# A change to a kernel

A Trainium2 kernel in Tile for eight cores. Each change is traced through the code before it is run; then its result is given, and at the end why.

## The inputs

From the reference program:

~~~python
kernel_name = 'mk_conv_attn_hybrid_d2_conv_nchw512_r4_6087c5'
~~~

The reference program's inputs, by name, type and shape, before any split over the cores:

~~~text
x: bfloat16 [32, 128, 32, 32]
L0_conv_gn_w: bfloat16 [128]
L0_conv_gn_b: bfloat16 [128]
L0_conv_qkv_w: bfloat16 [384, 128]
L0_conv_qkv_b: bfloat16 [384]
L0_conv_proj_w: bfloat16 [128, 128]
L0_conv_proj_b: bfloat16 [128]
L1_attn_in_proj_w: bfloat16 [384, 128]
L1_attn_in_proj_b: bfloat16 [384]
L1_attn_out_w: bfloat16 [128, 128]
L1_attn_out_b: bfloat16 [128]
L1_attn_ln1_g: bfloat16 [128]
L1_attn_ln1_b: bfloat16 [128]
L1_attn_w1: bfloat16 [512, 128]
L1_attn_b1: bfloat16 [512]
L1_attn_w2: bfloat16 [128, 512]
L1_attn_b2: bfloat16 [128]
L1_attn_ln2_g: bfloat16 [128]
L1_attn_ln2_b: bfloat16 [128]
L1_ffn_kernel: bfloat16 [128, 128]
L1_ffn_bias: bfloat16 [128]
L1_ffn_input_scale: bfloat16 [1]
L1_ffn_kernel_scale: bfloat16 [1]
L1_ffn_output_grad_scale: bfloat16 [1]
~~~

## The kernel

This version passes the check below.

~~~python
import numpy as np
import ml_dtypes
from concourse import mybir
import concourse.bass as bass
from concourse.kernels.custom_comms.mesh import tile_mesh_allgather_device
from concourse.libnrt import ArmIdentity, get_dma_mask_from_physical
F32 = mybir.dt.float32
BF = mybir.dt.bfloat16
U16 = mybir.dt.uint16
I32 = mybir.dt.int32
A = mybir.AluOpType
AF = mybir.ActivationFunctionType
ET = mybir.EngineType
AX = mybir.AxisListType
NB = 4
CH = 512
def input_shard_spec():
    return {"x": (("core_a", "core_b", "hbm"), None, None, None)}
GAP = 2
LIVE = 8
PACE = 3
HEAD = 18
LAM = 1.0
HOLD = 1200
ALT = 100
HALVED = set()
PIECES3 = [(NB - 1, 0, 512), (NB - 1, 512, 1024)]
WARM = (8, 2, 2, 0)
RC_MAX = 1e25
RC_MIN = 1e-25
def _const_arrays():
    bf = ml_dtypes.bfloat16
    ident = np.eye(128, dtype=np.float32)
    cen = ident - 1.0 / 128
    sel = np.zeros((128, 2, 32), np.float32)
    for s in range(2):
        sel[:, s, 16 * s:16 * s + 16] = 1.0 / 128
    sc = np.zeros((128, 8), np.float32)
    for g in range(8):
        sc[16 * g, g] = 1.0
    cb = np.concatenate([ident, cen, sel.reshape(128, 64), sc], axis=1).astype(bf)
    grp = np.kron(np.eye(32), np.full((4, 4), 0.25)).astype(np.float32)
    c = np.arange(128)
    me = (((c >> 4) & 1) == 0).astype(np.float32)
    cf = np.concatenate([grp, me[:, None], 1 - me[:, None]], axis=1).astype(np.float32)
    return cb, cf
class Model:
    def __init__(self):
        self.e = {"pe": 0.0, "act": 0.0, "dve": 0.0, "pool": 0.0}
        self.t = 0.0
        self.out = 0.0
        self.slots = {"G": [0.0] * 8}
        self.used = []
        self.pool = True
    def begin(self, t):
        self.t = self.out = t
        self.used = []
    def slot(self, kind):
        q = self.slots[kind]
        f = q.pop(0)
        f = f if f < 1e11 else self.e["pe"] + 900
        q.append(1e12)
        self.e["pe"] = max(self.e["pe"], f)
        self.used.append((kind, q, len(q) - 1))
    def pe(self, cost):
        self.e["pe"] = max(self.e["pe"], self.t) + cost
    def op(self, eng, cost, after="pe"):
        t0 = max(self.t, self.e["pe"] + 170) if after == "pe" else self.out
        self.e[eng] = max(self.e[eng], t0) + cost
        self.out = max(self.out, self.e[eng] + 60)
    def fin(self, eng, cost):
        return max(self.e[eng], max(self.t, self.e["pe"] + 170)) + cost
    def end(self):
        self.out = max(self.out, self.e["pe"])
        for k, q in self.slots.items():
            for i, v in enumerate(q):
                if v == 1e12:
                    q[i] = self.out
        return self.out
def kernel(tc, ins, outs):
    nc = tc.nc
    out = outs[0]
    PS = bass.MemoryType.PSUM
    arms = {ArmIdentity(k, n=128).logical: ArmIdentity(k, n=128) for k in range(128)}
    cb_np, cf_np = _const_arrays()
    cb_d = nc.inline_tensor(cb_np, name="cst_bf")
    cf_d = nc.inline_tensor(cf_np, name="cst_f")
    M = Model()
    from contextlib import ExitStack
    with ExitStack() as es:
        P = lambda name, bufs, **k: es.enter_context(tc.tile_pool(name=name, bufs=bufs, **k))
        wp = P("wp", 1)
        bigp = P("big", 3)
        sl = P("sl", 1)
        class Sel:
            def __init__(self, pool):
                self.pool = pool
            def tile(self, shape, dt, tag, name, **k):
                if not safe[0]:
                    return self.pool.tile(shape, dt, tag=tag, name=name, **k)
                tag = {"zsq1": "zsq", "zsq2": "zsq", "zsq3": "zsq", "zsq4": "zsq", "z2": "z", "z3": "z", "z4": "z",
                       "aT": "zsq", "y": "q", "qE512": "zsq", "Pn": "hh", "sd": "hh", "y2": "On", "t2": "u", "yq": "k", "qw512": "xh"}.get(tag, tag)
                return sl.tile(shape, dt, tag="s" + tag, name="s" + name)
        safe = [False]
        big = Sel(bigp)
        wk = Sel(P("wk", 2))
        sm = Sel(P("sm", 4))
        psG = P("psG", 8, space=PS)
        V, S, T, GP = nc.vector, nc.scalar, nc.tensor, nc.gpsimd
        def G(shape=(128, 512), dt=F32):
            M.slot("G")
            return psG.tile(list(shape), dt, tag="G", name="g")
        def mm(o, l, r, start=True, stop=True):
            n = 1
            for d in r.shape[1:]:
                n *= d
            M.pe(max(25, n * 0.515))
            T.matmul(o, l, r, start=start, stop=stop)
        def tr(o, i):
            M.pe(66)
            T.transpose(o, i, ident)
        def evac(o, p, bias=None, relu=False):
            n = 1
            for d in o.shape[1:]:
                n *= d
            ca, cd = 50 + .83 * n + (94 if bias is not None else 0), 64 + 1.04 * n + (60 if bias is not None else 0)
            if M.fin("act", ca) <= M.fin("dve", cd):
                M.op("act", ca)
                if bias is None:
                    S.copy(o, p)
                else:
                    S.activation(o, p, AF.Relu if relu else AF.Identity, bias=bias)
            else:
                M.op("dve", cd)
                if bias is None:
                    V.tensor_copy(o, p)
                elif relu:
                    V.tensor_scalar(o, p, bias, 0.0, A.add, A.max)
                else:
                    V.tensor_scalar(o, p, bias, None, A.add)
        def tt(o, a, b, op):
            w = o.shape[-1] / 512
            fp = max(M.e["pool"], M.out) + 50 + 1060 * w
            fd = max(M.e["dve"], M.out) + (1 + LAM) * (60 + 300 * w)
            if fp < fd and M.pool and not safe[0]:
                M.op("pool", 50 + 1060 * w, "out")
                GP.tensor_tensor(o, a, b, op)
            else:
                M.op("dve", 60 + 300 * w, "out")
                V.tensor_tensor(o, a, b, op)
        def evac_sq(z, zsq, p, bias):
            w = z.shape[-1] / 512
            cd, ca, cs, cp = 120 + 540 * w, 144 + 427 * w, 60 + 300 * w, 50 + 1060 * w
            d0, a0 = M.fin("dve", cd), M.fin("act", ca)
            z0 = min(a0, d0) + 60
            zc = ca if a0 <= d0 else cd
            both = max(a0, d0) + LAM * (ca + cd)
            sdve = max(M.e["dve"] if a0 <= d0 else d0, z0) + cs + LAM * (zc + cs)
            spool = max(M.e["pool"], z0) + cp + LAM * zc if M.pool else 1e15
            if safe[0] or both < min(sdve, spool):
                M.op("dve", cd)
                V.tensor_scalar(z, p, bias, None, A.add)
                M.op("act", ca)
                S.activation(zsq, p, AF.Square, bias=bias)
            else:
                evac(z, p, bias)
                if spool < sdve:
                    M.op("pool", cp, "out")
                    GP.tensor_tensor(zsq, z, z, A.mult)
                else:
                    M.op("dve", cs, "out")
                    V.tensor_tensor(zsq, z, z, A.mult)
        S.preload_act_table_set("natural_log_exp_and_others")
        xs = [wp.tile([128, 1024], BF, name=f"xs{b}") for b in range(NB)]
        cb = wp.tile([128, 328], BF, name="cb")
        cf = wp.tile([128, 130], F32, name="cf")
        wqkv = wp.tile([128, 3, 128], BF, name="wqkv")
        rowsg = wp.tile([2, 128], BF, name="rowsg")
        dm = wp.tile([128, 512], BF, name="dm")
        tc.keep_in_program_order(V.memset(dm[:], 0.0))
        rows0 = wp.tile([4, 128], BF, name="rows0")
        rows1 = wp.tile([14, 128], BF, name="rows1")
        wpr = wp.tile([128, 128], BF, name="wpr")
        xv = [ins["x"][b].rearrange("c h w -> c (h w)") for b in range(NB)]
        nc.sync.dma_start(out=xs[0][:, 0:512], in_=xv[0][:, 0:512])
        nc.scalar.dma_start(out=xs[0][:, 512:1024], in_=xv[0][:, 512:1024])
        nc.sync.dma_start(out=wqkv[:], in_=ins["L0_conv_qkv_w"].rearrange("(t o) c -> o t c", t=3))
        nc.sync.dma_start(out=cf[:], in_=cf_d[:])
        nc.scalar.dma_start(out=cb[:], in_=cb_d[:])
        tc.keep_in_program_order(nc.gpsimd.dma_start(out=rowsg[0:1, :], in_=ins["L0_conv_gn_w"].rearrange("(t c) -> t c", t=1)))
        nc.gpsimd.dma_start(out=rowsg[1:2, :], in_=ins["L0_conv_gn_b"].rearrange("(t c) -> t c", t=1))
        nc.sync.dma_start(out=wpr[:], in_=ins["L0_conv_proj_w"][:, :])
        ri = {"L0_conv_gn_w": 0, "L0_conv_gn_b": 1}
        def load_rows(tile, src, engs):
            r0 = 0
            for i, (nm, n) in enumerate(src):
                ri[nm] = r0
                engs[i % len(engs)].dma_start(out=tile[r0:r0 + n, :], in_=ins[nm].rearrange("(t c) -> t c", t=n))
                r0 += n
        load_rows(rows0, [("L0_conv_qkv_b", 3), ("L0_conv_proj_b", 1)], [nc.scalar])
        nc.sync.dma_start(out=xs[1][:], in_=xv[1])
        win = wp.tile([128, 3, 128], BF, name="win")
        wo = wp.tile([128, 128], BF, name="wo")
        w1 = wp.tile([128, 4, 128], BF, name="w1")
        w2 = wp.tile([128, 512], BF, name="w2")
        wf = wp.tile([128, 128], BF, name="wf")
        scb = wp.tile([128, 2], BF, name="scb")
        nc.sync.dma_start(out=win[:], in_=ins["L1_attn_in_proj_w"].rearrange("(t o) c -> o t c", t=3))
        load_rows(rows1, [("L1_attn_in_proj_b", 3), ("L1_attn_out_b", 1), ("L1_attn_ln1_g", 1), ("L1_attn_ln1_b", 1),
                          ("L1_attn_b1", 4), ("L1_attn_b2", 1), ("L1_attn_ln2_g", 1), ("L1_attn_ln2_b", 1), ("L1_ffn_bias", 1)],
                  [nc.gpsimd, nc.sync])
        nc.sync.dma_start(out=wo[:], in_=ins["L1_attn_out_w"][:, :])
        nc.sync.dma_start(out=w1[:], in_=ins["L1_attn_w1"].rearrange("(t o) c -> o t c", t=4))
        nc.sync.dma_start(out=w2[:], in_=ins["L1_attn_w2"][:, :])
        nc.sync.dma_start(out=wf[:], in_=ins["L1_ffn_kernel"][:, :])
        nc.gpsimd.dma_start(out=scb[:, 0:1], in_=ins["L1_ffn_input_scale"].rearrange("(a b) -> a b", a=1).to_broadcast([128, 1]))
        nc.gpsimd.dma_start(out=scb[:, 1:2], in_=ins["L1_ffn_kernel_scale"].rearrange("(a b) -> a b", a=1).to_broadcast([128, 1]))
        for b in range(2, NB):
            nc.sync.dma_start(out=xs[b][:], in_=xv[b])
        ident = cb[:, 0:128]
        cen = cb[:, 128:256]
        grp = cf[:, 0:128]
        me, mo = cf[:, 128:129], cf[:, 129:130]
        def sel(s):
            return cb[:, 256 + 32 * s:288 + 32 * s]
        ones = wp.tile([128, 1], BF, name="ones")
        V.memset(ones[:], 1.0)
        epsc = wp.tile([128, 1], F32, name="epsc")
        V.memset(epsc[:], 1e-5)
        sel8 = wp.tile([128, 8, 128], BF, name="sel8")
        rcall = wp.tile([128, 2 * NB, 36], F32, name="rcall")
        cols = {}
        def columns(rows, key):
            n = rows.shape[0]
            pc = G((128, n), BF)
            tc.keep_in_program_order(T.transpose(pc[:], rows[:], cb[0:n, 0:n]))
            colb = wp.tile([128, n], BF, name="colb" + key)
            colf = wp.tile([128, n], F32, name="colf" + key)
            tc.keep_in_program_order(V.tensor_copy(colf[:], pc[:]))
            if key != "g":
                V.tensor_copy(colb[:], pc[:])
            cols[key] = (colb, colf)
        def ck(nm):
            return "g" if "_gn_" in nm else "0" if nm.startswith("L0") else "1"
        def cB(nm, k=0, n=1):
            return cols[ck(nm)][0][:, ri[nm] + k:ri[nm] + k + n]
        def cF(nm, k=0, n=1):
            return cols[ck(nm)][1][:, ri[nm] + k:ri[nm] + k + n]
        scale0 = 128.0 ** -0.5
        W = {}
        gnst = [None] * NB
        def gnstats(b):
            st = sm.tile([128, 12], F32, tag="st", name="st")
            tc.keep_in_program_order(V.bn_stats(st[:, 0:6], xs[b][:, 0:512]))
            tc.keep_in_program_order(V.bn_stats(st[:, 6:12], xs[b][:, 512:1024]))
            mv = sm.tile([128, 2], F32, tag="mv", name="mv")
            V.bn_aggr(mv[:], st[:])
            V.scalar_tensor_tensor(mv[:, 1:2], mv[:, 0:1], mv[:, 0:1], mv[:, 1:2], A.mult, A.add)
            M.op("dve", 1450, "out")
            gnst[b] = mv
        gnc = [None] * NB
        gpr = [None] * NB
        vts = [None] * NB
        pts = {}
        def gn(b):
            mv = gnst[b]
            pm = G((128, 2))
            mm(pm[:], grp, mv[:])
            gm = sm.tile([128, 2], F32, tag="gm", name="gm")
            V.tensor_copy(gm[:], pm[:])
            ng = sm.tile([128, 1], F32, tag="ng", name="ng")
            V.scalar_tensor_tensor(ng[:], gm[:, 0:1], gm[:, 0:1], gm[:, 1:2], A.mult, A.subtract)
            M.op("dve", 200)
            rl = sm.tile([128, 1], F32, tag="rl", name="rl")
            S.activation(rl[:], ng[:], AF.Ln, bias=epsc[:], scale=-1.0)
            S.activation(rl[:], rl[:], AF.Exp, scale=-0.5)
            M.op("act", 340, "out")
            gw = cF("L0_conv_gn_w")
            mw = sm.tile([128, 1], F32, tag="mw", name="mw")
            V.tensor_scalar(mw[:], gm[:, 0:1], gw, -1.0, A.mult, A.mult)
            bbb = sm.tile([128, 1], BF, tag="bbb", name="bbb")
            V.tensor_scalar(bbb[:], mw[:], rl[:], cF("L0_conv_gn_b"), A.mult, A.add)
            L = sm.tile([128, 128], BF, tag="L", name="L")
            V.tensor_scalar(L[:], W["g0f"][:], rl[:], gw, A.mult, A.mult)
            asc = sm.tile([128, 1], F32, tag="asc", name="asc")
            V.tensor_scalar(asc[:], rl[:], W["gws"][:], None, A.mult)
            M.op("dve", 800, "out")
            yield
            g = big.tile([128, 1024], BF, tag="gp", name="gp")
            ps = [G(), G()]
            pb = G((128, 2))
            mm(pb[:, 0:1], W["g0b"][:], bbb[:])
            mm(ps[0][:], L[:], xs[b][:, 0:512])
            mm(pb[:, 1:2], W["r0b"][:], bbb[:])
            mm(ps[1][:], L[:], xs[b][:, 512:1024])
            be = sm.tile([128, 1], F32, tag="be", name="be")
            V.tensor_scalar(be[:], pb[:, 0:1], W["bqk"][:], asc[:], A.add, A.mult)
            M.op("dve", 150)
            V.tensor_scalar(g[:, 0:512], ps[0][:], asc[:], be[:], A.mult, A.add)
            M.op("dve", 660)
            S.activation(g[:, 512:1024], ps[1][:], AF.Identity, bias=be[:], scale=asc[:])
            M.op("act", 660)
            c1 = sm.tile([128, 1], F32, tag="c1", name="c1")
            V.tensor_scalar(c1[:], pb[:, 1:2], W["c0"][:], None, A.add)
            M.op("dve", 130)
            gnc[b] = c1
            gpr[b] = g
            yield
            yield from gn_v(b, rl)
        def gn_v(b, rl):
            R = sm.tile([128, 128], BF, tag="R", name="R")
            V.tensor_scalar(R[:], W["r0f"][:], rl[:], cF("L0_conv_gn_w"), A.mult, A.mult)
            vt = big.tile([128, 8, 129], BF, tag="vt", name="vt")
            (V if safe[0] else GP).memset(vt[:, :, 128:129], 1.0)
            for h in range(2):
                p = G()
                for j in range(4):
                    m = h * 4 + j
                    mm(p[:, j * 128:(j + 1) * 128], xs[b][:, m * 128:(m + 1) * 128], R[:])
                evac(vt[:, h * 4:(h + 1) * 4, 0:128], p[:].rearrange("p (j c) -> p j c", j=4))
                if h == 0:
                    yield
            vts[b] = vt
        def start0():
            pin = tc.keep_in_program_order
            xb = xs[0]
            pd = G()
            def warm(k, n=512):
                for _ in range(k):
                    pin(T.matmul(pd[:, 0:n], dm[:, 0:128], dm[:, 0:n], start=True, stop=True))
            def pm(o, l, r):
                pin(T.matmul(o, l, r, start=True, stop=True))
            warm(WARM[0])
            st = sm.tile([128, 12], F32, tag="st", name="st")
            pin(V.bn_stats(st[:, 0:6], xb[:, 0:512]))
            pin(V.bn_stats(st[:, 6:12], xb[:, 512:1024]))
            mv = sm.tile([128, 2], F32, tag="mv", name="mv")
            pin(V.bn_aggr(mv[:], st[:]))
            pin(V.scalar_tensor_tensor(mv[:, 1:2], mv[:, 0:1], mv[:, 0:1], mv[:, 1:2], A.mult, A.add))
            pq = G((128, 128))
            pm(pq[:], wqkv[:, 0, :], wqkv[:, 1, :])
            g0f = wp.tile([128, 128], F32, name="g0f")
            g0b = wp.tile([128, 128], BF, name="g0b")
            pin(S.copy(g0f[:], pq[:]))
            pin(S.copy(g0b[:], pq[:]))
            pgr = G((128, 2))
            pm(pgr[:], grp, mv[:])
            gm = sm.tile([128, 2], F32, tag="gm", name="gm")
            pin(V.tensor_copy(gm[:], pgr[:]))
            ng = sm.tile([128, 1], F32, tag="ng", name="ng")
            pin(V.scalar_tensor_tensor(ng[:], gm[:, 0:1], gm[:, 0:1], gm[:, 1:2], A.mult, A.subtract))
            columns(rowsg, "g")
            pt = G((128, 128), BF)
            pin(T.transpose(pt[:], wpr[:], ident))
            warm(WARM[1], 256)
            wprT = wp.tile([128, 128], BF, name="wprT")
            pin(S.copy(wprT[:], pt[:]))
            rl = sm.tile([128, 1], F32, tag="rl", name="rl")
            pin(S.activation(rl[:], ng[:], AF.Ln, bias=epsc[:], scale=-1.0))
            pin(S.activation(rl[:], rl[:], AF.Exp, scale=-0.5))
            gw = cF("L0_conv_gn_w")
            mw = sm.tile([128, 1], F32, tag="mw", name="mw")
            pin(V.tensor_scalar(mw[:], gm[:, 0:1], gw, -1.0, A.mult, A.mult))
            columns(rows0, "0")
            gws = wp.tile([128, 1], F32, name="gws")
            pin(V.tensor_scalar(gws[:], gw, scale0, None, A.mult))
            pr = G((128, 128))
            pm(pr[:], wqkv[:, 2, :], wprT[:])
            warm(WARM[2], 256)
            pk = G((128, 2))
            pm(pk[:, 0:1], wqkv[:, 1, :], cB("L0_conv_qkv_b", 0))
            pm(pk[:, 1:2], wprT[:], cB("L0_conv_qkv_b", 2))
            bbb = sm.tile([128, 1], BF, tag="bbb", name="bbb")
            pin(V.tensor_scalar(bbb[:], mw[:], rl[:], cF("L0_conv_gn_b"), A.mult, A.add))
            L = sm.tile([128, 128], BF, tag="L", name="L")
            pin(V.tensor_scalar(L[:], g0f[:], rl[:], gw, A.mult, A.mult))
            bqk = wp.tile([128, 1], F32, name="bqk")
            pin(V.tensor_copy(bqk[:], pk[:, 0:1]))
            asc = sm.tile([128, 1], F32, tag="asc", name="asc")
            pin(S.activation(asc[:], rl[:], AF.Copy, scale=gws[:]))
            r0f = wp.tile([128, 128], F32, name="r0f")
            r0b = wp.tile([128, 128], BF, name="r0b")
            pin(S.copy(r0f[:], pr[:]))
            pin(S.copy(r0b[:], pr[:]))
            pb = G((128, 2))
            ps = [G((128, 256)), G((128, 256)), G()]
            pm(pb[:, 0:1], g0b[:], bbb[:])
            pm(ps[0][:], L[:], xb[:, 0:256])
            pm(ps[1][:], L[:], xb[:, 256:512])
            pm(ps[2][:], L[:], xb[:, 512:1024])
            be = sm.tile([128, 1], F32, tag="be", name="be")
            pin(V.tensor_scalar(be[:], pb[:, 0:1], bqk[:], asc[:], A.add, A.mult))
            g = big.tile([128, 1024], BF, tag="gp", name="gp")
            pin(V.tensor_scalar(g[:, 0:256], ps[0][:], asc[:], be[:], A.mult, A.add))
            pin(S.activation(g[:, 256:512], ps[1][:], AF.Identity, bias=be[:], scale=asc[:]))
            pin(V.tensor_scalar(g[:, 512:1024], ps[2][:], asc[:], be[:], A.mult, A.add))
            warm(WARM[3], 256)
            gpr[0] = g
            W.update(g0f=g0f, g0b=g0b, gws=gws, wprT=wprT, r0f=r0f, r0b=r0b, bqk=bqk)
            M.e.update(pe=7300.0, act=7700.0, dve=8300.0)
            M.slots["G"][:] = [7600.0] * 8
            M.out = 7700.0
            return pb, pk, bbb, rl
        def start0_v(pb, pk, bbb, rl):
            mm(pb[:, 1:2], W["r0b"][:], bbb[:])
            c0 = wp.tile([128, 1], F32, name="c0")
            V.tensor_scalar(c0[:], pk[:, 1:2], cF("L0_conv_proj_b"), None, A.add)
            c1 = sm.tile([128, 1], F32, tag="c1", name="c1")
            V.tensor_scalar(c1[:], pb[:, 1:2], c0[:], None, A.add)
            M.op("dve", 260)
            W["c0"] = c0
            gnc[0] = c1
            yield from gn_v(0, rl)
        def score0(b, c):
            PT = big.tile([128, 8, 512], BF, tag="PT", name="PT", bufs=3)
            pts[b, c] = PT
            if safe[0]:
                for n in range(4):
                    n0 = c * 512 + n * 128
                    ph = [G(), G()]
                    mx = sm.tile([128, 2], F32, tag="mx0", name="mx0")
                    for h in range(2):
                        mm(ph[h][:], gpr[b][:, n0:n0 + 128], xs[b][:, h * 512:(h + 1) * 512])
                        V.tensor_reduce(mx[:, h:h + 1], ph[h][:], op=A.max, axis=AX.X)
                    V.tensor_scalar(mx[:, 0:1], mx[:, 0:1], mx[:, 1:2], -1.0, A.max, A.mult)
                    Pn = wk.tile([128, 1024], BF, tag="Pn", name="Pn")
                    for h in range(2):
                        S.activation(Pn[:, h * 512:(h + 1) * 512], ph[h][:], AF.Exp, bias=mx[:, 0:1])
                    p = G((128, 8, 128), BF)
                    for m in range(8):
                        tr(p[:, m, :], Pn[:, m * 128:(m + 1) * 128])
                    V.tensor_copy(PT[:, :, n * 128:(n + 1) * 128], p[:])
                return
            for m in range(0, 8, 2):
                for h in range(2):
                    p = G()
                    mm(p[:], xs[b][:, (m + h) * 128:(m + h + 1) * 128], gpr[b][:, c * 512:(c + 1) * 512])
                    S.activation(PT[:, m + h, :], p[:], AF.Exp)
                    M.op("act", 478)
                yield
        def prep():
            GP.tensor_copy(sel8[:], cb[:, 320:328].unsqueeze(2).to_broadcast([128, 8, 128]))
            M.op("pool", 1000, "out")
            columns(rows1, "1")
            pw = G((128, 384), BF)
            for t in range(3):
                tr(pw[:, t * 128:(t + 1) * 128], win[:, t, :])
            winT = wp.tile([128, 384], BF, name="winT")
            evac(winT[:], pw[:])
            yield
            pw = G((128, 384))
            mm(pw[:], cen, winT[:])
            wq = wp.tile([128, 128], BF, name="wq")
            V.tensor_scalar(wq[:], pw[:, 0:128], 0.25, None, A.mult)
            wkv = wp.tile([128, 256], BF, name="wkv")
            evac(wkv[:], pw[:, 128:384])
            bq = wp.tile([128, 1], F32, name="bq")
            V.tensor_scalar(bq[:], cF("L1_attn_in_proj_b", 0), 0.25, None, A.mult)
            M.op("dve", 300, "out")
            yield
            pw = G((128, 512), BF)
            for t in range(4):
                tr(pw[:, t * 128:(t + 1) * 128], w1[:, t, :])
            w1T = wp.tile([128, 512], BF, name="w1T")
            evac(w1T[:], pw[:])
            pw = G((128, 128))
            mm(pw[:], wo[:], cen)
            cwo = wp.tile([128, 128], BF, name="cwo")
            evac(cwo[:], pw[:])
            yield
            w1g = wp.tile([128, 512], BF, name="w1g")
            V.tensor_scalar(w1g[:], w1T[:], cF("L1_attn_ln1_g"), None, A.mult)
            pw = G((128, 4))
            for t in range(4):
                mm(pw[:, t:t + 1], w1T[:, t * 128:(t + 1) * 128], cB("L1_attn_ln1_b"))
            b1e = wp.tile([128, 4], F32, name="b1e")
            V.tensor_tensor(b1e[:], pw[:], cF("L1_attn_b1", 0, 4), A.add)
            tmp = sm.tile([128, 1], BF, tag="tmpb", name="tmpb")
            V.tensor_scalar(tmp[:], cF("L1_attn_b2"), cF("L1_attn_ln1_b"), None, A.add)
            pw = G((128, 4))
            mm(pw[:, 0:1], cen, cB("L1_attn_out_b"), True, False)
            mm(pw[:, 0:1], cwo[:], cB("L1_attn_in_proj_b", 2), False, True)
            mm(pw[:, 1:2], cen, tmp[:])
            mm(pw[:, 2:3], cen, cB("L1_attn_ln2_b"))
            cz = wp.tile([128, 3], F32, name="cz")
            V.tensor_copy(cz[:], pw[:, 0:3])
            M.op("dve", 600)
            yield
            pw = G()
            for t in range(4):
                mm(pw[:, t * 128:(t + 1) * 128], w2[:, t * 128:(t + 1) * 128], cen)
            cw2 = wp.tile([128, 512], BF, name="cw2")
            evac(cw2[:], pw[:])
            cg1 = wp.tile([128, 128], BF, name="cg1")
            V.tensor_scalar(cg1[:], cen, cF("L1_attn_ln1_g"), None, A.mult)
            bfin = wp.tile([128, 1], F32, name="bfin")
            V.tensor_scalar(bfin[:], cF("L1_ffn_bias"), cF("L1_attn_ln2_b"), None, A.add)
            M.op("dve", 300)
            yield
            sc = wp.tile([128, 2], F32, name="sc")
            V.tensor_copy(sc[:], scb[:])
            s2 = wp.tile([128, 2], F32, name="s2")
            V.tensor_tensor(s2[:, 0:1], sc[:, 0:1], sc[:, 0:1], A.mult)
            V.tensor_scalar(s2[:, 1:2], s2[:, 0:1], 1e-5, None, A.mult)
            sin = wp.tile([128, 1], F32, name="sin")
            V.scalar_tensor_tensor(sin[:], sc[:, 0:1], -1.0, sc[:, 0:1], A.mult, A.max)
            isk = wp.tile([128, 1], F32, name="isk")
            V.reciprocal(isk[:], sc[:, 1:2])
            ky = wp.tile([128, 128], BF, name="ky")
            V.tensor_scalar(ky[:], wf[:], isk[:], None, A.mult)
            kq = wp.tile([128, 128], BF, name="kq")
            quant(kq[:], ky[:], [128, 128])
            kqs = wp.tile([128, 128], BF, name="kqs")
            V.tensor_scalar(kqs[:], kq[:], sin[:], sc[:, 1:2], A.mult, A.mult)
            M.op("dve", 1000, "out")
            W.update(wq=wq, wk=wkv[:, 0:128], wv=wkv[:, 128:256], bq=bq, cwo=cwo, cz=cz, w1g=w1g, b1e=b1e,
                     cw2=cw2, cg1=cg1, g2=cF("L1_attn_ln2_g"), bfin=bfin, s2=s2, kq=kqs)
        def quant(o, y, shape):
            E = wk.tile(shape, BF, tag="qE" + str(shape[1]), name="qE")
            V.tensor_scalar(E[:].bitcast(U16), y.bitcast(U16), 0x7F80, None, A.bitwise_and)
            V.tensor_scalar(E[:], E[:], 2.0 ** -6, 24.0, A.max, A.mult)
            M.op("dve", 410, "out")
            w_ = wk.tile(shape, BF, tag="qw" + str(shape[1]), name="qw")
            tt(w_[:], y, E[:], A.add)
            tt(w_[:], w_[:], E[:], A.subtract)
            V.tensor_scalar(o, w_[:], 448.0, -448.0, A.min, A.max)
            M.op("dve", 205, "out")
        def ln_apply(o, z, zsq, eps=None, scl=1.0, g=None):
            n = z.shape[-1]
            pv = G((128, 64))
            for s in range(2):
                for j in range(4):
                    c = (j * 128 + s * 64) if n == 512 else j * 64
                    M.pe(10)
                    T.matmul(pv[32 * j:32 * j + 32, :], sel(s), zsq[:, c:c + 64], start=s == 0, stop=s == 1)
            rs = sm.tile([128, 64], F32, tag="rs", name="rs")
            S.activation(rs[:], pv[:], AF.Ln, bias=epsc[:] if eps is None else eps, scale=scl)
            M.op("act", 200)
            rb = sm.tile([128, 64], BF, tag="rb", name="rb")
            S.activation(rb[:], rs[:], AF.Exp, scale=-0.5)
            M.op("act", 105, "out")
            yield
            pbc = G((128, n))
            for q in range(n // 64):
                mm(pbc[:, q * 64:(q + 1) * 64], sel8[:, q * 512 // n, :], rb[:])
            w = n / 512
            fa = M.fin("dve", 70 + 535 * w)
            fc = M.fin("act", 50 + 428 * w) + 60
            fb = min(max(M.e["dve"], fc) + 60 + 300 * w, max(M.e["pool"], fc) + 50 + 1060 * w)
            if fb + ALT < fa and not safe[0]:
                rbc = wk.tile([128, n], BF, tag="rbc", name="rbc")
                if g is None:
                    S.copy(rbc[:], pbc[:])
                else:
                    S.activation(rbc[:], pbc[:], AF.Copy, scale=g)
                M.op("act", 50 + 428 * w + (0 if g is None else 94))
                tt(o, z, rbc[:], A.mult)
            elif g is None:
                V.tensor_tensor(o, pbc[:], z, A.mult)
                M.op("dve", 70 + 535 * w)
            else:
                V.scalar_tensor_tensor(o, pbc[:], g, z, A.mult, A.mult)
                M.op("dve", 70 + 535 * w)
            yield
        def av0(b, c, On, rc0):
            for h in range(2):
                p = G((128, 2, 129))
                for jj in range(2):
                    n = h * 2 + jj
                    for m in range(8):
                        mm(p[:, jj, :], pts[b, c][:, m, n * 128:(n + 1) * 128], vts[b][:, m, :], m == 0, m == 7)
                rc = rc0[:, h * 2:h * 2 + 2].unsqueeze(2)
                V.reciprocal(rc, p[:, :, 128:129])
                V.tensor_tensor(On[:, h * 2:h * 2 + 2, :], p[:, :, 0:128], rc.to_broadcast([128, 2, 128]), A.mult)
                M.op("dve", 420)
                yield
        osb = [wp.tile([128, 1024], BF, name=f"osb{b}") for b in range(NB)]
        v1s = [wp.tile([128, 4, 8, 17], BF, name=f"v1_{i}") for i in range(4)]
        for v1 in v1s:
            GP.memset(v1[:, :, :, 16:17], 1.0)
        def stageC(b, c):
            tk = slice(c * CH, (c + 1) * CH)
            rc0 = rcall[:, b * 2 + c, :]
            yield from score0(b, c)
            On = wk.tile([128, 4, 128], BF, tag="On", name="On")
            yield from av0(b, c, On, rc0)
            t = wk.tile([128, CH], BF, tag="t", name="t", bufs=LIVE)
            p = G()
            on_pe = M.e["dve"] - M.e["act"] > 500
            if on_pe:
                mm(p[:], ident, xs[b][:, tk], True, False)
            for j in range(4):
                mm(p[:, j * 128:(j + 1) * 128], On[:, j, :], ident, j == 0 and not on_pe, j == 3)
            if on_pe:
                S.activation(t[:], p[:], AF.Identity, bias=gnc[b][:])
                M.op("act", 571)
            else:
                V.scalar_tensor_tensor(t[:], p[:], gnc[b][:], xs[b][:, tk], A.add, A.add)
                M.op("dve", 660)
            yield
            p = G()
            mm(p[:], cen, t[:])
            zsq = wk.tile([128, CH], BF, tag="zsq1", name="zsq")
            S.activation(zsq[:], p[:], AF.Square)
            M.op("act", 478)
            u = wk.tile([128, CH], BF, tag="u", name="u", bufs=4)
            yield
            yield from ln_apply(u[:], t[:], zsq)
            q = wk.tile([128, CH], BF, tag="q", name="q")
            p = G()
            mm(p[:], W["wq"][:], u[:])
            evac(q[:], p[:], W["bq"][:])
            k = wk.tile([128, CH], BF, tag="k", name="k")
            p = G()
            mm(p[:], W["wk"], u[:])
            evac(k[:], p[:])
            q2 = wk.tile([128, 2, CH], BF, tag="q2", name="q2")
            V.tensor_scalar(q2[:, 0, :], q[:], me, None, A.mult)
            V.tensor_scalar(q2[:, 1, :], q[:], mo, None, A.mult)
            M.op("dve", 460, "out")
            yield
            if safe[0]:
                v1 = wk.tile([128, 4, 8, 17], BF, tag="v1", name="v1")
                V.memset(v1[:, :, :, 16:17], 1.0)
            else:
                v1 = v1s[(b * 2 + c) % 4]
            p = G()
            for j in range(4):
                mm(p[:, j * 128:(j + 1) * 128], u[:, j * 128:(j + 1) * 128], W["wv"])
            evac(v1[:, :, :, 0:16], p[:].rearrange("p (b h d) -> p b h d", b=4, h=8))
            yield
            pe = wk.tile([128, 4, 256], BF, tag="pe", name="pe")
            if safe[0]:
                for r in range(4):
                    p = G((128, 256))
                    for bl in range(4):
                        for w in range(4):
                            t0 = bl * 128 + w * 32
                            for j in range(2):
                                c0_ = bl * 64 + j * 32
                                T.matmul(p[32 * w:32 * w + 32, c0_:c0_ + 32], q2[32 * r:32 * r + 32, j, t0:t0 + 32],
                                         k[32 * r:32 * r + 32, t0:t0 + 32], start=True, stop=True)
                    sv = p[:].rearrange("p (g k) -> p g k", g=8)
                    mx = sm.tile([128, 8, 1], F32, tag="mx1", name="mx1")
                    V.tensor_reduce(mx[:, :, 0], sv, op=A.max, axis=AX.X)
                    d = wk.tile([128, 8, 32], F32, tag="sd", name="sd")
                    V.tensor_tensor(d[:], sv, mx[:].to_broadcast([128, 8, 32]), A.subtract)
                    eb = wk.tile([128, 256], BF, tag="eb", name="eb")
                    S.activation(eb[:], d[:].rearrange("p g k -> p (g k)"), AF.Exp)
                    V.transpose(pe[:, r, :], eb[:])
            for rp in range(0 if safe[0] else 2):
                ph = [G((128, 256)), G((128, 256))]
                for bl in range(4):
                    for w in range(4):
                        for rr in range(2):
                            r = rp * 2 + rr
                            t0 = bl * 128 + w * 32
                            M.pe(8)
                            T.matmul(ph[rr][32 * w:32 * w + 32, bl * 64:bl * 64 + 64].rearrange("p (j q) -> p j q", j=2),
                                     k[32 * r:32 * r + 32, t0:t0 + 32], q2[32 * r:32 * r + 32, :, t0:t0 + 32],
                                     start=True, stop=True)
                for rr in range(2):
                    S.activation(pe[:, rp * 2 + rr, :], ph[rr][:], AF.Exp)
                    M.op("act", 265)
                yield
            at = wk.tile([128, 4, 128], BF, tag="at", name="at")
            for wpi in range(2):
                ph = [G((128, 8, 17)), G((128, 8, 17))]
                for h in range(8):
                    for bl in range(4):
                        for ww in range(2):
                            w = wpi * 2 + ww
                            q0 = bl * 64 + (h % 2) * 32
                            M.pe(5)
                            T.matmul(ph[ww][32 * bl:32 * bl + 32, h, :], pe[32 * w:32 * w + 32, h // 2, q0:q0 + 32],
                                     v1[32 * w:32 * w + 32, bl, h, :], start=True, stop=True)
                for ww in range(2):
                    w = wpi * 2 + ww
                    rc = rc0[:, 4 + 8 * w:12 + 8 * w].unsqueeze(2)
                    V.reciprocal(rc, ph[ww][:, :, 16:17])
                    V.tensor_tensor(at[:, w, :].rearrange("p (h d) -> p h d", h=8), ph[ww][:, :, 0:16],
                                    rc.to_broadcast([128, 8, 16]), A.mult)
                    M.op("dve", 310)
                yield
            p = G((128, 4, 128), BF)
            for w in range(4):
                tr(p[:, w, :], at[:, w, :])
            aT = wk.tile([128, CH], BF, tag="aT", name="aT")
            ao, ai = aT[:].rearrange("p (b w q) -> p w b q", b=4, w=4), p[:].rearrange("p w (b q) -> p w b q", b=4)
            if M.fin("act", 478) + ALT < M.fin("dve", 335):
                S.copy(ao, ai)
                M.op("act", 478)
            else:
                V.tensor_copy(ao, ai)
                M.op("dve", 335)
            yield
            if (b, c) in HALVED and not safe[0]:
                mid[b, c] = (u, aT, t)
            else:
                yield from tail(b, c, u, aT, t, 0, CH)
        mid = {}
        def tail(b, c, u, aT, t, lo, n):
            tk = slice(c * CH + lo, c * CH + lo + n)
            us, ts = u[:, lo:lo + n], t[:, lo:lo + n]
            h = "" if n == CH else "h"
            def tl(tag, bufs=2):
                return wk.tile([128, n], BF, tag=tag + h, name=tag, **({"bufs": bufs} if n == CH else {}))
            p = G((128, n))
            mm(p[:], cen, us, True, False)
            mm(p[:], W["cwo"][:], aT[:, lo:lo + n], False, True)
            z, zsq = tl("z2"), tl("zsq2")
            evac_sq(z[:], zsq[:], p[:], W["cz"][:, 0:1])
            xh = tl("xh", 3)
            yield
            yield from ln_apply(xh[:], z[:], zsq)
            hh = wk.tile([128, 4, n], BF, tag="hh" + h, name="hh")
            for f in range(4):
                p = G((128, n))
                mm(p[:], W["w1g"][:, f * 128:(f + 1) * 128], xh[:])
                evac(hh[:, f, :], p[:], W["b1e"][:, f:f + 1], True)
                if f % 2:
                    yield
            p = G((128, n))
            mm(p[:], W["cg1"][:], xh[:], True, False)
            for f in range(4):
                mm(p[:], W["cw2"][:, f * 128:(f + 1) * 128], hh[:, f, :], False, f == 3)
            z, zsq = tl("z3"), tl("zsq3")
            evac_sq(z[:], zsq[:], p[:], W["cz"][:, 1:2])
            y2 = tl("y2")
            yield
            yield from ln_apply(y2[:], z[:], zsq, g=W["g2"])
            t2 = tl("t2", 3)
            M.begin(M.t)
            tt(t2[:], y2[:], ts, A.add)
            yield
            p = G((128, n))
            mm(p[:], cen, t2[:])
            z, zsq = tl("z4"), tl("zsq4")
            evac_sq(z[:], zsq[:], p[:], W["cz"][:, 2:3])
            y = tl("y")
            yield
            yield from ln_apply(y[:], z[:], zsq, eps=W["s2"][:, 1:2], scl=W["s2"][:, 0:1])
            yq = tl("yq")
            M.begin(M.t)
            quant(yq[:], y[:], [128, n])
            yield
            p = G((128, n))
            mm(p[:], W["kq"][:], yq[:])
            V.scalar_tensor_tensor(osb[b][:, tk], p[:], W["bfin"][:], t2[:], A.add, A.add)
            M.op("dve", 120 + 540 * n / 512)
        recv = [nc.dram_tensor(f"recv{b}", [7, 128, 1024], BF) for b in range(NB)]
        sall = [nc.dram_tensor(f"sall{b}", [8, 128, 1024], BF) for b in range(NB)]
        recv_s = wp.tile([128, 7, 512], BF, name="recv_s")
        def rv(b, q, lo, hi):
            q = slice(0, 7) if q is None else q - 1
            return recv_s[:, q, lo - 512:hi - 512] if b == NB - 1 and lo >= 512 else recv[b][q, :, lo:hi]
        fmine = wp.tile([128, 16], BF, name="fmine")
        fall = wp.tile([128, 8, 16], BF, name="fall")
        fi = wp.tile([1, 1], I32, name="fi")
        pieces = [(b, 0, 1024) for b in range(NB - 2)] + [(NB - 2, 0, 512), (NB - 2, 512, 1024)] + PIECES3
        with tc.collective(replica_groups=[list(range(8))], shared_outs=[r[:] for r in recv] + [recv_s[:], fall[:]], sems=len(pieces) + 1) as cc:
            def send(i):
                b, lo, hi = pieces[i]
                for arm in tc.SwitchCoreId([ET.Pool, ET.SP], n=128):
                    r = arm.logical % 8
                    if r:
                        dst = arms[arm.logical - r]
                        cc.remote_dma(rv(b, r, lo, hi), osb[b][:, lo:hi], remote_sem=cc.sems[i], pid=dst.pa.pnc,
                                      routing_id=arm.pa.rid, dma_engine_mask=get_dma_mask_from_physical(arm.pa.phys, dst.pa.phys))
                    else:
                        if i == 0:
                            cc.wait_entry_barrier(synchronizes=[])
                        n = sum(bin(get_dma_mask_from_physical(arms[arm.logical + q].pa.phys, arm.pa.phys)).count("1") for q in range(1, 8))
                        ov = lambda q: out[4 * q + b].rearrange("c h w -> c (h w)")[:, lo:hi]
                        nc.sync.dma_start(out=ov(0), in_=osb[b][:, lo:hi])
                        cc.wait_inc(cc.sems[i], n, acquire=[rv(b, None, lo, hi)])
                        src = rv(b, None, lo, hi)
                        if src.tensor.name != recv_s[:].tensor.name:
                            src = src.rearrange("q c f -> c q f")
                        nc.sync.dma_start(out=out.rearrange("(q b) c h w -> b c q (h w)", b=NB)[b, :, 1:8, lo:hi], in_=src)
            flags = {}
            def flag():
                f = wp.tile([128, 2], F32, name="fl")
                V.tensor_reduce(f[:, 0:1], rcall[:], op=A.max, axis=AX.XY)
                V.tensor_reduce(f[:, 1:2], rcall[:], op=A.min, axis=AX.XY)
                V.tensor_scalar(f[:, 0:1], f[:, 0:1], RC_MAX, None, A.is_gt)
                V.tensor_scalar(f[:, 1:2], f[:, 1:2], RC_MIN, None, A.is_lt)
                V.tensor_tensor(fmine[:], f[:, 0:1].to_broadcast([128, 16]), f[:, 1:2].to_broadcast([128, 16]), A.max)
                M.op("dve", 1200, "out")
                cc.remote_dma_broadcast_einops(fall[:], fmine[:], remote_sem=cc.sems[len(pieces)], repeat="R p f -> S p R f")
            def flag_in():
                cc.wait_inc(cc.sems[len(pieces)], 16, acquire=[fall[:]])
                p = G((1, 128))
                mm(p[:], ones[:], fall[:].rearrange("p r f -> p (r f)"))
                fm = wp.tile([1, 1], F32, name="fm")
                V.tensor_reduce(fm[:], p[:], op=A.max, axis=AX.X)
                V.tensor_copy(fi[:], fm[:])
                M.op("dve", 300)
            class Job:
                def __init__(self, kind, b, c, gen, kind0="G"):
                    self.kind, self.b, self.c, self.gen = kind, b, c, gen
                    self.ready, self.idx, self.need = 0.0, 0, kind0
            sent = 0
            fin = set()
            queue = []
            def flush(now):
                while queue and queue[0][1] + HOLD < now:
                    send(queue.pop(0)[0])
            def step(j):
                nonlocal sent
                M.begin(j.ready)
                try:
                    j.need = next(j.gen) or "G"
                    j.idx += 1
                    j.ready = M.end()
                    return True
                except StopIteration:
                    M.end()
                    j.idx = 10 ** 6
                    if j.kind == "C" and (j.b, j.c) in mid:
                        for lo in (0, 256):
                            x = Job("T", j.b, j.c, tail(j.b, j.c, *mid[j.b, j.c], lo, 256))
                            x.ready, x.idx, x.lo = M.out, HEAD, lo
                            cj.append(x)
                        cj.remove(j)
                        j.kind = "H"
                    if j.kind in "CT":
                        for x in range(4 if j.kind == "C" else 2):
                            fin.add((j.b, j.c * 4 + x + (j.lo // 128 if j.kind == "T" else 0)))
                        while sent < len(pieces):
                            b, lo, hi = pieces[sent]
                            if all((b, x) in fin for x in range(lo // 128, hi // 128)):
                                queue.append((sent, M.out))
                                sent += 1
                            else:
                                break
                    return False
            M.begin(0.0)
            s0v = start0()
            g0 = Job("N", 0, 0, start0_v(*s0v))
            cj = [Job("C", b, c, stageC(b, c)) for b in range(NB) for c in range(2)]
            for j in cj:
                j.ready = M.out
            g0.ready = M.out
            M.begin(M.e["dve"])
            gnstats(1)
            s1 = M.out
            step(cj[0])
            while step(g0):
                pass
            pj = Job("P", 0, 0, prep())
            pj.ready = M.e["pe"]
            gj = {b: Job("N", b, 0, gn(b)) for b in range(1, NB)}
            stats = [2]
            gj[1].ready = s1 + 900
            gdone = {0}
            pdone = False
            while any(j.idx < 10 ** 6 for j in cj):
                cand = []
                nlive = sum(0 < j.idx < 10 ** 6 for j in cj)
                for i, j in enumerate(cj):
                    if j.idx >= 10 ** 6:
                        continue
                    if j.b not in gdone:
                        continue
                    if j.idx == 0 and (nlive >= LIVE or (i >= 3 and cj[i - 3].idx < 6)):
                        continue
                    if i and j.kind == "C" and cj[i - 1].idx < j.idx + GAP:
                        continue
                    if j.kind == "T" and any(x.kind == "C" and x.idx < j.idx + GAP for x in cj):
                        continue
                    if j.idx >= 8 and not pdone:
                        continue
                    cand.append((min(i, 7) * PACE + j.idx, j))
                for b, j in gj.items():
                    if j.idx < 10 ** 6 and b < stats[0] and b - 1 in gdone and cj[2 * b - 2].idx >= 1:
                        cand.append((2 * b * PACE - 6 + j.idx, j))
                if not pdone and cj[0].idx >= 2:
                    cand.append((2 + j.idx, pj))
                def start(j):
                    return max(j.ready, M.e["pe"], M.slots[j.need][0])
                s0 = min(start(j) for _, j in cand)
                pri, j = min((x for x in cand if start(x[1]) <= s0 + 150), key=lambda x: x[0])
                M.pool = sum(x.idx < 10 ** 6 for x in cj) > 2
                while stats[0] < NB and cj[0].idx >= 2 and gj[stats[0]].b <= len(gdone):
                    b = stats[0]
                    M.begin(M.e["pe"])
                    gnstats(b)
                    gj[b].ready = M.end()
                    stats[0] += 1
                flush(M.e["pe"])
                alive = step(j)
                if j.kind in "CTH" and not flags and all(x.idx >= 16 for x in cj):
                    flags[0] = True
                    M.begin(j.ready)
                    flag()
                    M.end()
                if all(x.idx == 10 ** 6 for x in cj):
                    flush(1e12)
                if j.kind in "CTH" and len(flags) == 1 and cj[-1].idx >= 27:
                    flags[1] = True
                    M.begin(j.ready)
                    flag_in()
                    M.end()
                if not alive and j.kind == "N":
                    gdone.add(j.b)
                if not alive and j.kind == "P":
                    pdone = True
        bad = nc.values_load(fi[0:1, 0:1], engines=[ET.PE, ET.Activation, ET.DVE, ET.Pool, ET.SP], min_val=0, max_val=128,
                             skip_runtime_bounds_check_because="only compared with zero")
        with tc.If(bad > 0):
            safe[0] = True
            for b in range(NB):
                M.begin(0.0)
                gnstats(b)
                for _ in gn(b):
                    pass
                for c in range(2):
                    for _ in stageC(b, c):
                        pass
                tile_mesh_allgather_device(tc, sall[b][:], osb[b][:], "R p f -> S R p f", replica_groups=[list(range(8))])
                for q in range(8):
                    nc.scalar.dma_start(out=out[4 * q + b].rearrange("c h w -> c (h w)"), in_=sall[b][q])
~~~

## The check

Each version is built for the chip and then run in the instruction-level simulator with its race detector on. The run must end, and the outputs must be finite and agree with the reference within bounds. A version can fail by a data race, a semaphore race, a deadlock, NaN or inf, wrong values, a read of memory that it has not written, or a refusal by the build. The simulator fills memory that was never written with NaN and refuses most reads of bytes that still belong to an earlier tile. Tile gives a tile its slot at its first write; tiles of one tag take their slots in the order in which the code first writes them, while other ready work may be reordered; a deadlock over slots is found when the kernel is built. The race detector takes semaphore waits and drains, with what follows from them, as order. Queue order serves between TensorE's matmuls and transposes, except in the row-tile case below; on another engine it does not order a compute instruction's write after an earlier compute instruction's read, whatever the distance. It also counts as data races, when nothing orders them, two engines on one PSUM bank and 32-partition quadrant, reads included; two matmuls from different row tiles of one tiling mode into one bank and quadrant; and two Pool instructions in which different Q7 cores both read or both write the same 16 partitions, the cores being counted from each operand's start partition. A wait on an engine's compute instruction covers its earlier compute instructions. Most reads of SBUF or PSUM bytes last written under another tensor's name are refused, padding included.

## Change 1, to the kernel above

~~~diff
--- before.py
+++ after.py
@@ -857,6 +857,7 @@
             pdone = False
             while any(j.idx < 10 ** 6 for j in cj):
                 cand = []
+                pace = PACE if any(x.idx < 14 for x in cj) else 1
                 nlive = sum(0 < j.idx < 10 ** 6 for j in cj)
                 for i, j in enumerate(cj):
                     if j.idx >= 10 ** 6:
@@ -871,7 +872,7 @@
                         continue
                     if j.idx >= 8 and not pdone:
                         continue
-                    cand.append((min(i, 7) * PACE + j.idx, j))
+                    cand.append((min(i, 7) * pace + j.idx, j))
                 for b, j in gj.items():
                     if j.idx < 10 ** 6 and b < stats[0] and b - 1 in gdone and cj[2 * b - 2].idx >= 1:
                         cand.append((2 * b * PACE - 6 + j.idx, j))
~~~

### Trace

1. Hunk one adds `pace = PACE if any(x.idx < 14 for x in cj) else 1` at the top of each trip of the scheduling loop. It is a Python number; no buffer, bank, semaphore, tag or shape is named. Hunk two replaces `PACE` by `pace` in the priority of the `cj` jobs only; the `gj` and `pj` priorities keep `PACE` and their constants.

2. When does `pace` become 1? `cj` holds eight jobs, since `HALVED` is empty and `mid` stays empty. A finished job has `idx = 10 ** 6`, so it does not hold the test. On the first trip `cj[7].idx` is 0, so `pace` is 3 and the order matches the passing kernel. In a middle trip, with `cj[7].idx` at 13, it is still 3. Only once the last job has made 14 steps does it become 1, and `idx` never falls, so it stays 1.

3. Which steps are left then? Counting yields in `stageC`: `score0` 4, `av0` 2 (idx 6), t at 7, u's square at 8, `ln_apply` 9 and 10, q/k at 11, v1 at 12, two `pe` yields at 13 and 14, two `at` yields at 15 and 16, `aT` at 17. The tail adds z2 18, `ln_apply` 19 and 20, `hh` 21 and 22, y2's z3 at 23, `ln_apply` 24 and 25, t2 26, z4 27, `ln_apply` 28 and 29, yq 30, then the end. With the last job at 14, its `pe` writes are already emitted. The remaining work is `at`, `aT` and the tails.

4. Can the altered order break slot rotation? Suspicion: could a later job overtake an earlier one, so that a tag of 2 buffers takes a third tile while the first is still to be read? The gate `cj[i - 1].idx < j.idx + GAP` is untouched: job i at idx k steps only if job i-1 is at k+2 or more. For `aT` (written on the step into idx 17, read by the step into 18): for job i to write it, it is at 16 and job i-1 is at 18 or more, so the read is already emitted. For `at`, allocated on the step from 14 and last read on the step from 16: job i at 14 needs job i-1 at 16 or more, so at most two are open, with `bufs=2`. That closes on the count.

5. Longer lives: `xh` is written on the step from 19 and last read on the step from 22, with 3 buffers. Job i at 19 requires i-1 at 21 and i-2 at 23, so two are open. `hh` spans steps from 20 to 22: job i at 20 puts i-1 at 22 and i-2 at 24; two buffers hold. `t2` spans 25 to 30: i at 25, i-1 at 27, i-2 at 29, i-3 at 31, which is finished; three tiles in three slots. z2, z3, z4 and y2 span one to two steps. `u` is written at idx 8 and read to 17: i at 8 gives 10, 12, 14, 16 or more for earlier ones. That could open a fifth tile in four buffers, but all u's are first written before `pace` changes, so those steps are unaltered. `t` has 8.

6. Can the scheduler run out of candidates? `pace` alters the number in the tuple, not membership. `s0 = min(...)` and the `start(x[1]) <= s0 + 150` filter do not use it. Ties: `min(..., key=lambda x: x[0])` compares only the number, so equal priorities never compare `Job` objects. The leading unfinished job always satisfies its gate. No empty list arises.

7. Do sends and the flag keep order? `step` queues pieces in order through `sent`; `flush` pops the front. `flag()` fires once all idx reach 16, after every `rcall` write (the last is the step into 16). `flag_in` needs `cj[-1].idx >= 27`. Under the gate, the last job at 27 has its predecessors at 28 or more. A last job ending jumps to 10 ** 6, so the test also holds there. `flush(1e12)` still drains the queue when all are done. All cores trace one program, so semaphore counts agree.

8. Engine choices follow `M`: a new order may move a copy between ACT and DVE, or a product to Pool. `tt`, `evac_sq` and `ln_apply` send only SBUF tiles to `GP`; PSUM reads stay on `S` or `V`. Each form is legal. PSUM `G` tiles rotate over 8; the largest single step here is `hh` or `at` with two open, each released within its step except z's none. Nothing crosses a yield in the tail.

9. Row-tiled groups keep separate PSUM tiles: `ph[ww]` and `ph[rr]`, one per row tile, while the TensorE page asks for no shared bank across row tiles. In `ln_apply` the four output quadrants are column tiles. Reordering between whole steps does not alter that.

10. The riskiest change is the `t2` lifetime, closed by the untouched `GAP` gate at exactly three slots. No fault is found; a pass is forecast.

Verdict before the run: it passes the check (chance of passing: 94 in 100).

### Result

The version passed the check.

## Why change 1 passed

A near version deadlocked:

~~~text
concourse.bass_interp.DeadlockException: Deadlock detected!
Tile t2_3896 (needed by I-3897, InstTensorTensor from kernel.py::147) is waiting for a slot of tag 't2' (without tag= or offset=, a tile's tag is its name) of pool 'wk' (bufs=3); all of that tag's slots are held by t2_2791, t2_3717, t2_3796.
If the tiles on a line above must be live at the same time, raise bufs= for their tag or give some of them another tag.
Core 0, ins I-3964, InstMatmult from kernel.py::118 deadlocked waiting for instruction I-3897, InstTensorTensor from kernel.py::147 to complete in instruction I-3964
[cut]
~~~

From that version to this one:

~~~diff
--- before.py
+++ after.py
@@ -858,5 +858,5 @@
             while any(j.idx < 10 ** 6 for j in cj):
                 cand = []
-                pace = PACE if any(x.idx < 8 for x in cj) else 1
+                pace = PACE if any(x.idx < 14 for x in cj) else 1
                 nlive = sum(0 < j.idx < 10 ** 6 for j in cj)
                 for i, j in enumerate(cj):
~~~

The easiest place to break is tag `t2`, three slots, written on the step from 25 and last read by the closing `osb` step from 30. `cj[i - 1].idx < j.idx + GAP` is tested only when the later job steps, so afterwards the lead may be 1. With job i at 25 it guarantees 27, 28, 29 and 30 for the four jobs ahead, all unfinished. The gate alone therefore allows a fourth `t2`, and even a fifth.

What spaces jobs further is the key. At 3 per position, job i at 25 (3i+25) loses to job i-3 at 29 (3i+20). At 1 per position it wins, i+25 against i+26, among jobs startable within 150 of each other.

The near version dropped to 1 once all jobs reached 8. Jobs at the front were then starved and the later ones bunched. Its message shows this: t2_2791 still held with t2_3717 and t2_3796 when t2_3896 needs a slot; a PE matmul, I-3964, waits behind. The code and the message give the rule: a fourth write waits for a release.

`x.idx < 14` keeps the wide spacing six steps longer. Even then the keys alone do not exclude a fourth, so the pass rests on the modelled times; exact positions were not printed.

On a chip. No chip run of this version is shown, and a pass in the simulator leaves that open.

The trace in hindsight. The pass was reached by a wrong cause: the gate does not bound `t2`. Step 5 decided it and is false: "i-1 at 27, i-2 at 29, i-3 at 31, which is finished" should read 27, 28, 29, with i-4 at 30. Its "i-2 at 23, so two are open" for `xh` should be 22 and three; its "i-2 at 24" for `hh` 23; its "10, 12, 14, 16" for `u` 10, 11, 12, 13, and `u` is first written on the step from 9, not "at idx 8". It says z2, z3, z4 "span one to two steps"; each spans three. Step 10's "closed by the untouched `GAP` gate" falls with it. The result settles only that this order passes the check, with no slot cycle or race.

To carry over. When a change alters the order in which pipelined jobs are traced, recount a multi-step tag's live tiles from what the gate guarantees after each step: a lead tested only before a step shrinks by one per job. Then see whether the priority key supplies the rest.
